# A change to a kernel

A Trainium2 kernel in raw Bass. Each change is traced through the code before it is run; then its result is given, and at the end why.

## The inputs

From the reference program:

~~~python
kernel_name = 'mk_dlrm_tower_d1_rec_r8_e1c05f'
~~~

The reference program's inputs, by name, type and shape:

~~~text
dense_ctx: float32 [2048, 16]
ids: int32 [2048, 40]
tbl_0: float32 [12500, 64]
tbl_1: float32 [1000, 64]
tbl_2: float32 [1250, 64]
tbl_3: float32 [1000, 64]
tbl_4: float32 [12500, 64]
tbl_5: float32 [12500, 64]
tbl_6: float32 [1250, 64]
tbl_7: float32 [1250, 64]
tbl_8: float32 [12500, 64]
tbl_9: float32 [1250, 64]
tbl_10: float32 [125000, 64]
tbl_11: float32 [125000, 64]
tbl_12: float32 [1000, 64]
tbl_13: float32 [12500, 64]
tbl_14: float32 [1250, 64]
tbl_15: float32 [12500, 64]
tbl_16: float32 [12500, 64]
tbl_17: float32 [12500, 64]
tbl_18: float32 [1000, 64]
tbl_19: float32 [12500, 64]
tbl_20: float32 [1250, 64]
tbl_21: float32 [12500, 64]
tbl_22: float32 [1250, 64]
tbl_23: float32 [1000, 64]
tbl_24: float32 [1000, 64]
tbl_25: float32 [12500, 64]
tbl_26: float32 [12500, 64]
tbl_27: float32 [12500, 64]
tbl_28: float32 [1000, 64]
tbl_29: float32 [1250, 64]
tbl_30: float32 [1000, 64]
tbl_31: float32 [1250, 64]
tbl_32: float32 [1000, 64]
tbl_33: float32 [12500, 64]
tbl_34: float32 [1250, 64]
tbl_35: float32 [1000, 64]
tbl_36: float32 [12500, 64]
tbl_37: float32 [1250, 64]
tbl_38: float32 [1250, 64]
tbl_39: float32 [1250, 64]
W_top1: float32 [796, 512]
b_top1: float32 [512]
W_top2: float32 [512, 256]
b_top2: float32 [256]
W_top3: float32 [256, 1]
L0_rec_param: float32 [64, 780, 64]
~~~

## The kernel

This version passes the check below.

~~~python
import numpy as np
import concourse.bass as bass
import concourse.mybir as mybir
FIELDS, E, BATCH, DENSE = 40, 64, 2048, 16
H1, H2 = 512, 256
P = 128
B = 512
CHUNKS = BATCH // B
ROWT = B // P
KP = FIELDS // 2
TILES = [(k, i) for k in range(KP) for i in range(2 * k + 1)]
NT = len(TILES)
NP = NT // 2
WT = 4
NW = NT // WT
ZT = 64
NZ = -(-NT // ZT)
LAST_ROWS_FREE = 8
G_SLOTS, Q_SLOTS, W_SLOTS, T_SLOTS, R_SLOTS = 10, 4, 5, 3, 6
W_ON_VECTOR = (1, 3)
W_ON_POOL = tuple(s for s in range(W_SLOTS) if s not in W_ON_VECTOR)
SUMS = 2
LAG = 2
def pair_index(i, j):
    return i * FIELDS - i * (i + 1) // 2 + j - i - 1
def z_row(t, half):
    block, u = divmod(t, ZT)
    return block * P + 32 * (u % 4) + 2 * (u // 4) + half
EARLY_K = 4
EARLY_W = 4
def prep_at(k):
    return (k * k - 12) // 2
def low_at(k):
    return min(prep_at(k) + 2, k * k // 2)
def build(nc, dense_t, ids, tables, w_tiles, w1, b1, w2, b2, w3, y):
    from contextlib import ExitStack
    f32, f32r, i32 = mybir.dt.float32, mybir.dt.float32r, mybir.dt.int32
    ALU, ACT = mybir.AluOpType, mybir.ActivationFunctionType
    with ExitStack() as ctx:
        def sb(name, shape, dt=f32):
            return ctx.enter_context(nc.sbuf_tensor(name, shape, dt))
        def sem(name):
            return ctx.enter_context(nc.semaphore(name))
        ids_all = sb("ids_all", [P, BATCH // P, FIELDS], i32)
        ids_early = sb("ids_early", [P, ROWT, FIELDS // 2], i32)
        ids_late = sb("ids_late", [P, ROWT, FIELDS // 2], i32)
        rows = sb("rows", [P, G_SLOTS, ROWT, 2 * E])
        ident = sb("ident", [P, 8 + P])
        ones = sb("ones", [P, 62])
        q = sb("q", [P, Q_SLOTS, B])
        p = sb("p", [P, FIELDS - 1, B], f32r)
        w_raw = sb("w_raw", [P, W_SLOTS, WT * P])
        w_hi = sb("w_hi", [P, W_SLOTS, WT * P], f32r)
        w_lo = sb("w_lo", [P, W_SLOTS, WT * P], f32r)
        product = sb("product", [P, R_SLOTS, 2, B])
        z = sb("z", [P, NZ, B])
        h1 = product[:, 0:H1 // P // 2, :, :].rearrange("p s h b -> p (s h) b")
        dense_sb = sb("dense_sb", [DENSE, B])
        w1_sb = sb("w1_sb", [P, NZ, H1])
        w2_sb = sb("w2_sb", [P, H1 // P, H2])
        w3_sb = sb("w3_sb", [P, H2 // P])
        b1_sb = sb("b1_sb", [P, H1 // P])
        b2_sb = sb("b2_sb", [P, H2 // P])
        h2 = z[:, 0:H2 // P, :]
        y_sb = sb("y_sb", [1, B])
        t_ps = ctx.enter_context(nc.psum_tensor("t_ps", [P, T_SLOTS, 2, B], f32))
        z_ps = ctx.enter_context(nc.psum_tensor("z_ps", [P, B], f32))
        x_ps = ctx.enter_context(nc.psum_tensor("x_ps", [P, B], f32))
        ids_in = sem("ids_in")
        layers_in = sem("layers_in")
        dense_in = sem("dense_in")
        y_out = sem("y_out")
        ident_ready = sem("ident_ready")
        ones_ready = sem("ones_ready")
        ids_ready = sem("ids_ready")
        lookups_begun = sem("lookups_begun")
        raw_in = [sem(f"raw_in{s}") for s in range(W_SLOTS)]
        rows_in = [sem(f"rows_in{s}") for s in range(G_SLOTS)]
        x_ready = sem("x_ready")
        lo_vector = sem("lo_vector")
        lo_pool = sem("lo_pool")
        FREE_X, FREE_V, FREE_P, FREE_L = G_SLOTS, len(W_ON_VECTOR), len(W_ON_POOL), 2
        e_hi = sem("e_hi")
        e_ready = sem("e_ready")
        hi_ready = sem("hi_ready")
        t_ready = sem("t_ready")
        product_ready = sem("product_ready")
        summed = sem("summed")
        z_ready = sem("z_ready")
        layer_ps = sem("layer_ps")
        layer_sb = sem("layer_sb")
        PIECES = H1 // P + H2 // P + 1
        block = ctx.enter_context(nc.Block())
        def lo_of(g):
            turn, s = divmod(g, W_SLOTS)
            if s in W_ON_VECTOR:
                return lo_vector, len(W_ON_VECTOR) * KW, len(W_ON_VECTOR) * turn + W_ON_VECTOR.index(s), FREE_V
            return lo_pool, len(W_ON_POOL) * KW, len(W_ON_POOL) * turn + W_ON_POOL.index(s), FREE_P
        def layer_bank(piece):
            return t_ps[:, piece // 2 % T_SLOTS, piece % 2, :]
        KW = NW // W_SLOTS
        @block.sync
        def _(sp):
            sp.dma_start(ids_all[:], ids.rearrange("(t p) f -> p t f", p=P)).then_inc(ids_in, 16)
            def load_granules(c, j):
                for s in range(W_SLOTS):
                    free, _, n, _ = lo_of(s)
                    per_turn = len(W_ON_VECTOR) if s in W_ON_VECTOR else len(W_ON_POOL)
                    sp.wait_ge(free, c * (per_turn * KW) + j * per_turn + (n + 1))
                    col = j * (W_SLOTS * WT * P) + s * WT * P
                    for half in range(2):
                        sp.dma_start(w_raw[64 * half:64 * half + 64, s, :], w_tiles[:, bass.ds(col, WT * P)])\
                          .then_inc(raw_in[s], 16)
            load_granules(0, 0)
            sp.dma_start(w1_sb[:], w1).then_inc(layers_in, 16)
            sp.dma_start(b1_sb[:], b1).then_inc(layers_in, 16)
            sp.dma_start(w2_sb[:], w2).then_inc(layers_in, 16)
            sp.dma_start(b2_sb[:], b2).then_inc(layers_in, 16)
            sp.dma_start(w3_sb[:], w3).then_inc(layers_in, 16)
            with sp.Fori(1, KW) as j:
                load_granules(0, j)
            with sp.Fori(1, CHUNKS) as c:
                with sp.Fori(0, KW) as j:
                    load_granules(c, j)
        @block.gpsimd
        def _(pool):
            def copy_ids(c, late, nth):
                dst = ids_late if late else ids_early
                src = ids_all[:, bass.ds(c * ROWT, ROWT), (FIELDS // 2) * late:(FIELDS // 2) * (late + 1)]
                nc.gpsimd.tensor_copy(dst[:], src).then_inc(ids_ready, 1)
                pool.wait_ge(ids_ready, nth)
                pool.sem_inc(lookups_begun, 1)
            def lookup(c, k, m):
                t, h = divmod(m, 2)
                if m == 0:
                    pool.wait_ge(x_ready, c * KP + (k + 1))
                    pool.sem_inc(lookups_begun, 1)
                late, col = divmod(2 * k + h, FIELDS // 2)
                idx = (ids_late if late else ids_early)[:, t, col:col + 1]
                nc.gpsimd.indirect_dma_start(
                    rows[:, k % G_SLOTS, t, h * E:(h + 1) * E], None, tables[2 * k + h],
                    bass.IndirectOffsetOnAxis(idx, axis=0)).then_inc(rows_in[k % G_SLOTS], 16)
            def low_weights(c, g):
                s = g % W_SLOTS
                pool.wait_ge(hi_ready, c * NW + (g + 1))
                nc.gpsimd.tensor_tensor(w_lo[:, s, :], w_raw[:, s, :], w_hi[:, s, :].bitcast(f32),
                                        ALU.subtract).then_inc(lo_pool, 1)
            def lookup_at(k, m, first):
                if first:
                    return 0 if k < 4 else max(k * k // 2 - 12, 4 * k - 15) if k < 9 else 7 * k - 36 + m
                return (k - KP // 2) * 10 + m if k >= KP // 2 else -1
            def chunk(c, first, last):
                for n in range(NP):
                    if n == 0 and not first:
                        copy_ids(c, 1, c * 2 + 2)
                    if n == NP // 2 and not last:
                        copy_ids(c + 1, 0, c * 2 + 3)
                    for k in range(KP):
                        for m in range(2 * ROWT):
                            if lookup_at(k, m, first) == n:
                                lookup(c, k, m)
                            if k < KP // 2 and not last and NP // 2 + (8 if first else 10) * k + m == n:
                                lookup(c + 1, k, m)
                        if first and n == 0 and k < 2:
                            for g in FIRST_LOWS[k]:
                                low_weights(c, g)
                    for g in range(NW):
                        if g % W_SLOTS in W_ON_POOL and max(0, 2 * g - 5) == n and not (first and g < 3):
                            low_weights(c, g)
            FIRST_LOWS = [[g for g in gs if g in W_ON_POOL] for gs in ((0,), (1, 2))]
            pool.wait_ge(ids_in, 16)
            copy_ids(0, 0, 1)
            copy_ids(0, 1, 2)
            pool.sem_inc(lo_pool, FREE_P)
            nc.gpsimd.memset(ident[:], 0.0).then_inc(ident_ready, 1)
            pool.wait_ge(ident_ready, 1)
            nc.gpsimd.affine_select(out=ident[:], in_=ident[:], compare_op=ALU.not_equal, fill=1.0, base=8,
                                    pattern=[[-1, 8 + P]], channel_multiplier=1).then_inc(ident_ready, 1)
            pool.wait_ge(ident_ready, 2)
            chunk(0, True, False)
            with pool.Fori(1, CHUNKS - 1) as c:
                chunk(c, False, False)
            chunk(CHUNKS - 1, False, True)
        @block.scalar
        def _(act):
            def high_parts(c, k):
                act.wait_ge(x_ready, c * KP + (FREE_X + k + 1))
                if k >= Q_SLOTS:
                    act.wait_ge(product_ready, c * NP + (k - Q_SLOTS + 1) ** 2 // 2 + 1)
                x = x_ps[:, :]
                nc.scalar.copy(p[0:64, 2 * k, :], x[0:64, :])
                if 2 * k + 1 < FIELDS - 1:
                    nc.scalar.copy(p[64:128, 2 * k + 1, :], x[64:128, :])
                nc.scalar.copy(q[:, k % Q_SLOTS, :], x).then_inc(e_hi, 1)
            def high_weights(c, g):
                s = g % W_SLOTS
                if g >= W_SLOTS:
                    act.wait_ge(t_ready, c * NP + 2 * (g - W_SLOTS) + 2)
                act.wait_ge(raw_in[s], c * (32 * KW) + 32 * (g // W_SLOTS + 1))
                nc.scalar.copy(w_hi[:, s, :], w_raw[:, s, :]).then_inc(hi_ready, 1)
            def keep_z(c, block_):
                act.wait_ge(summed, c * NP + min((block_ + 1) * ZT // 2, NP))
                nc.scalar.copy(z[:, block_, :], z_ps[:, :]).then_inc(z_ready, 1)
            def chunk(c, first, last):
                act.dma_start(dense_sb[:], dense_t[:, bass.ds(c * B, B)]).then_inc(dense_in, 16)
                for n in range(NP):
                    if n == NP // 2 and not first:
                        act.wait_ge(y_out, c * 16)
                    for k in range(EARLY_K, KP):
                        if prep_at(k) == n:
                            high_parts(c, k)
                    for g in range(EARLY_W, NW):
                        if max(0, 2 * g - 6) == n:
                            high_weights(c, g)
                    for blk in range(NZ - 1):
                        if (blk + 1) * ZT // 2 + LAG == n:
                            keep_z(c, blk)
                keep_z(c, NZ - 1)
                if not last:
                    for g in range(EARLY_W):
                        high_weights(c + 1, g)
                act.wait_ge(layers_in, 80)
                for m in range(H1 // P):
                    if not last:
                        high_parts(c + 1, m)
                    act.wait_ge(layer_ps, c * PIECES + (m + 1))
                    nc.scalar.activation(h1[:, m, :], layer_bank(m), ACT.Relu, bias=b1_sb[:, m:m + 1])\
                      .then_inc(layer_sb, 1)
                for m in range(H2 // P):
                    act.wait_ge(layer_ps, c * PIECES + (H1 // P + m + 1))
                    nc.scalar.activation(h2[:, m, :], layer_bank(H1 // P + m), ACT.Relu, bias=b2_sb[:, m:m + 1])\
                      .then_inc(layer_sb, 1)
                act.wait_ge(layer_ps, c * PIECES + PIECES)
                nc.scalar.copy(y_sb[:], layer_bank(PIECES - 1)[0:1, :]).then_inc(layer_sb, 1)
                act.wait_ge(layer_sb, c * PIECES + (FREE_L + PIECES))
                act.dma_start(y[:, bass.ds(c * B, B)], y_sb[:]).then_inc(y_out, 16)
            act.sem_inc(layer_sb, FREE_L)
            for g in range(EARLY_W):
                high_weights(0, g)
            for k in range(EARLY_K):
                high_parts(0, k)
            chunk(0, True, False)
            with act.Fori(1, CHUNKS - 1) as c:
                chunk(c, False, False)
            chunk(CHUNKS - 1, False, True)
            act.wait_ge(y_out, CHUNKS * 16)
        @block.vector
        def _(dve):
            def low_parts(c, k):
                dve.wait_ge(e_hi, c * KP + (k + 1))
                x = x_ps[:, :]
                last = nc.vector.tensor_tensor(p[64:128, 2 * k, :], x[0:64, :], p[0:64, 2 * k, :].bitcast(f32),
                                               ALU.subtract)
                if 2 * k + 1 < FIELDS - 1:
                    last = nc.vector.tensor_tensor(p[0:64, 2 * k + 1, :], x[64:128, :],
                                                   p[64:128, 2 * k + 1, :].bitcast(f32), ALU.subtract)
                last.then_inc(e_ready, 1)
            def low_weights(c, g):
                s = g % W_SLOTS
                dve.wait_ge(hi_ready, c * NW + (g + 1))
                nc.vector.tensor_tensor(w_lo[:, s, :], w_raw[:, s, :], w_hi[:, s, :].bitcast(f32),
                                        ALU.subtract).then_inc(lo_vector, 1)
            def products(c, n):
                k0, k1 = TILES[2 * n][0], TILES[2 * n + 1][0]
                if n >= R_SLOTS:
                    dve.wait_ge(summed, c * NP + (n - R_SLOTS + 1))
                dve.wait_ge(t_ready, c * NP + (n + 1))
                out, t = product[:, n % R_SLOTS, :, :], t_ps[:, n % T_SLOTS, :, :]
                if k0 == k1:
                    both = q[:, k0 % Q_SLOTS:k0 % Q_SLOTS + 1, :].to_broadcast([P, 2, B])
                    nc.vector.tensor_tensor(out, t, both, ALU.mult).then_inc(product_ready, 1)
                else:
                    nc.vector.tensor_tensor(out[:, 0, :], t[:, 0, :], q[:, k0 % Q_SLOTS, :], ALU.mult)
                    nc.vector.tensor_tensor(out[:, 1, :], t[:, 1, :], q[:, k1 % Q_SLOTS, :], ALU.mult)\
                      .then_inc(product_ready, 1)
            dve.sem_inc(lo_vector, FREE_V)
            nc.vector.memset(ones[:], 0.0).then_inc(ones_ready, 1)
            dve.wait_ge(ones_ready, 1)
            nc.vector.memset(ones[0:64, 30:31], 1.0).then_inc(ones_ready, 1)
            nc.vector.memset(ones[64:128, 31:32], 1.0).then_inc(ones_ready, 1)
            def chunk(c, last):
                for n in range(NP):
                    for k in range(EARLY_K, KP):
                        if low_at(k) == n:
                            low_parts(c, k)
                    for g in range(NW):
                        if g % W_SLOTS in W_ON_VECTOR and max(0, 2 * g - 5) == n:
                            low_weights(c, g)
                    products(c, n)
                if not last:
                    for k in range(EARLY_K):
                        low_parts(c + 1, k)
            for k in range(EARLY_K):
                low_parts(0, k)
            with dve.Fori(0, CHUNKS - 1) as c:
                chunk(c, False)
            chunk(CHUNKS - 1, True)
        @block.tensor
        def _(pe):
            def transpose_rows(c, k):
                if k >= 1:
                    pe.wait_ge(e_ready, c * KP + k)
                pe.wait_ge(rows_in[k % G_SLOTS],
                           c * (KP // G_SLOTS * 128) + 128 * (k // G_SLOTS + 1))
                for t in range(ROWT):
                    last = nc.tensor.transpose(x_ps[:, t * P:(t + 1) * P],
                                               rows[:, k % G_SLOTS, t, :], ident[:, 8:8 + P])
                last.then_inc(x_ready, 1)
            def multiply(c, n):
                g = 2 * n // WT
                if 2 * n % WT == 0:
                    done, per_chunk, nth, start = lo_of(g)
                    pe.wait_ge(done, c * per_chunk + (start + nth + 1))
                if n >= T_SLOTS:
                    pe.wait_ge(product_ready, c * NP + (n - T_SLOTS + 1))
                for h in range(2):
                    k, i = TILES[2 * n + h]
                    if i == 0:
                        pe.wait_ge(e_ready, c * KP + (k + 1))
                    w = slice((2 * n + h) % WT * P, ((2 * n + h) % WT + 1) * P)
                    nc.tensor.matmul(t_ps[:, n % T_SLOTS, h, :], w_lo[:, g % W_SLOTS, w], p[:, i, :],
                                     start=True, stop=False)
                    last = nc.tensor.matmul(t_ps[:, n % T_SLOTS, h, :], w_hi[:, g % W_SLOTS, w], p[:, i, :],
                                            start=False, stop=True)
                last.then_inc(t_ready, 1)
            def sum_features(c, n):
                if 2 * n == (NZ - 1) * ZT:
                    pe.wait_ge(dense_in, c * 16 + 16)
                pe.wait_ge(product_ready, c * NP + (n + 1))
                for h in range(2):
                    blk, u = divmod(2 * n + h, ZT)
                    group, s = u % 4, u // 4
                    if u == 0 and blk >= 1:
                        pe.wait_ge(z_ready, c * NZ + blk)
                    last_of_group = min(ZT, NT - blk * ZT) // 4 - 1
                    last = nc.tensor.matmul(z_ps[32 * group:32 * group + 32, :],
                                            ones[:, 30 - 2 * s:62 - 2 * s], product[:, n % R_SLOTS, h, :],
                                            start=(s == 0), stop=(s == last_of_group))
                    if blk == NZ - 1 and u == 0:
                        nc.tensor.matmul(z_ps[0:32, :], ident[0:DENSE, 0:32], dense_sb[:, :],
                                         start=False, stop=False)
                last.then_inc(summed, 1)
            def layer(c, first_piece, pieces, weights, x, kt, early):
                for m in range(pieces):
                    piece = first_piece + m
                    if early:
                        transpose_rows(c + 1, m)
                    for j in range(kt):
                        if first_piece > 0 and m == 0:
                            pe.wait_ge(layer_sb, c * PIECES + (FREE_L + first_piece - kt + j + 1))
                        last = nc.tensor.matmul(layer_bank(piece), weights[:, j, m * P:(m + 1) * P],
                                                x[:, j, :], start=(j == 0), stop=(j == kt - 1))
                    last.then_inc(layer_ps, 1)
            pe.sem_inc(x_ready, FREE_X)
            pe.wait_ge(ident_ready, 2)
            pe.wait_ge(ones_ready, 3)
            def chunk(c, last):
                pe.wait_ge(layer_sb, c * PIECES + FREE_L)
                for n in range(NP):
                    for k in range(EARLY_K, KP):
                        if prep_at(k) == n:
                            transpose_rows(c, k)
                    multiply(c, n)
                    if (n - LAG + 1) % SUMS == 0 and n - LAG + 1 >= SUMS:
                        for s in range(n - LAG + 1 - SUMS, n - LAG + 1):
                            sum_features(c, s)
                for n in range((NP - LAG) // SUMS * SUMS, NP):
                    sum_features(c, n)
                pe.wait_ge(layers_in, 80)
                pe.wait_ge(z_ready, c * NZ + NZ)
                layer(c, 0, H1 // P, w1_sb, z, NZ, not last)
                layer(c, H1 // P, H2 // P, w2_sb, h1, H1 // P, False)
                for j in range(H2 // P):
                    pe.wait_ge(layer_sb, c * PIECES + (FREE_L + PIECES - H2 // P + j))
                    mm = nc.tensor.matmul(layer_bank(PIECES - 1)[0:1, :], w3_sb[:, j:j + 1], h2[:, j, :],
                                          start=(j == 0), stop=(j == H2 // P - 1))
                mm.then_inc(layer_ps, 1)
            for k in range(EARLY_K):
                transpose_rows(0, k)
            with pe.Fori(0, CHUNKS - 1) as c:
                chunk(c, False)
            chunk(CHUNKS - 1, True)
def kernel(**inputs):
    import concourse.bacc as bacc
    from concourse.bass_utils import run_bass_kernel_spmd
    a = {n: np.asarray(v) for n, v in inputs.items()}
    param = a["L0_rec_param"]
    w_tiles = np.zeros((E, NT, 2, E), param.dtype)
    w1 = np.zeros((NZ * P, H1), a["W_top1"].dtype)
    for t, (k, i) in enumerate(TILES):
        for half in range(2):
            if i < 2 * k + half:
                w_tiles[:, t, half] = param[:, pair_index(i, 2 * k + half)].T
                w1[z_row(t, half)] = a["W_top1"][pair_index(i, 2 * k + half)]
    at = (NZ - 1) * P + LAST_ROWS_FREE
    w1[at:at + DENSE] = a["W_top1"][FIELDS * (FIELDS - 1) // 2:]
    def by_partition(x):
        return np.ascontiguousarray(x.reshape(-1, P, x.shape[-1]).transpose(1, 0, 2))
    arrays = {
        "dense_t": np.ascontiguousarray(a["dense_ctx"].T),
        "ids": np.ascontiguousarray(a["ids"]),
        "w_tiles": w_tiles.reshape(E, NT * P),
        "w1": by_partition(w1),
        "b1": np.ascontiguousarray(a["b_top1"].reshape(-1, P).T),
        "w2": by_partition(a["W_top2"]),
        "b2": np.ascontiguousarray(a["b_top2"].reshape(-1, P).T),
        "w3": np.ascontiguousarray(a["W_top3"].reshape(-1, P).T),
    }
    for f in range(FIELDS):
        arrays[f"tbl_{f}"] = np.ascontiguousarray(a[f"tbl_{f}"])
    nc = bacc.Bacc("TRN2", target_bir_lowering=False, num_devices=1)
    d = {n: nc.dram_tensor(n, v.shape, mybir.dt.from_np(v.dtype), kind="ExternalInput").ap()
         for n, v in arrays.items()}
    y = nc.dram_tensor("y", (1, BATCH), mybir.dt.float32, kind="ExternalOutput").ap()
    build(nc, d["dense_t"], d["ids"], [d[f"tbl_{f}"] for f in range(FIELDS)], d["w_tiles"],
          d["w1"], d["b1"], d["w2"], d["b2"], d["w3"], y)
    r = run_bass_kernel_spmd(nc, [arrays], core_ids=[0])
    return r.results[0]["y"].reshape(BATCH, 1)
~~~

## The check

Each version is built for the chip and then run in the instruction-level simulator with its race detector on. The run must end, and the outputs must be finite and agree with the reference within bounds. A version can fail by a data race, a semaphore race, a deadlock, NaN or inf, wrong values, a read of memory that it has not written, or a refusal by the build. The simulator fills memory that was never written with NaN and refuses most reads of bytes that still belong to an earlier tile. The race detector takes semaphore waits and drains, with what follows from them, as order. Queue order serves between TensorE's matmuls and transposes, except in the row-tile case below; on another engine it does not order a compute instruction's write after an earlier compute instruction's read, whatever the distance. It also counts as data races, when nothing orders them, two engines on one PSUM bank and 32-partition quadrant, reads included; two matmuls from different row tiles of one tiling mode into one bank and quadrant; and two Pool instructions in which different Q7 cores both read or both write the same 16 partitions, the cores being counted from each operand's start partition. A wait on an engine's compute instruction covers its earlier compute instructions. Most reads of SBUF or PSUM bytes last written under another tensor's name are refused, padding included.

## Change 1, to the kernel above

~~~diff
--- before.py
+++ after.py
@@ -27,7 +27,7 @@
     block, u = divmod(t, ZT)
     return block * P + 32 * (u % 4) + 2 * (u // 4) + half
 EARLY_K = 4
-EARLY_W = 4
+EARLY_W = 3
 def prep_at(k):
     return (k * k - 12) // 2
 def low_at(k):
@@ -101,7 +101,8 @@
         KW = NW // W_SLOTS
         @block.sync
         def _(sp):
-            sp.dma_start(ids_all[:], ids.rearrange("(t p) f -> p t f", p=P)).then_inc(ids_in, 16)
+            by_row = ids.rearrange("(t p) f -> p t f", p=P)
+            sp.dma_start(ids_early[:], by_row[:, 0:ROWT, 0:FIELDS // 2]).then_inc(ids_in, 16)
             def load_granules(c, j):
                 for s in range(W_SLOTS):
                     free, _, n, _ = lo_of(s)
@@ -112,12 +113,16 @@
                         sp.dma_start(w_raw[64 * half:64 * half + 64, s, :], w_tiles[:, bass.ds(col, WT * P)])\
                           .then_inc(raw_in[s], 16)
             load_granules(0, 0)
+            sp.dma_start(ids_late[:], by_row[:, 0:ROWT, FIELDS // 2:FIELDS]).then_inc(ids_in, 16)
+            with sp.Fori(1, KW // 2) as j:
+                load_granules(0, j)
+            sp.dma_start(ids_all[:], by_row).then_inc(ids_in, 16)
             sp.dma_start(w1_sb[:], w1).then_inc(layers_in, 16)
             sp.dma_start(b1_sb[:], b1).then_inc(layers_in, 16)
             sp.dma_start(w2_sb[:], w2).then_inc(layers_in, 16)
             sp.dma_start(b2_sb[:], b2).then_inc(layers_in, 16)
             sp.dma_start(w3_sb[:], w3).then_inc(layers_in, 16)
-            with sp.Fori(1, KW) as j:
+            with sp.Fori(KW // 2, KW) as j:
                 load_granules(0, j)
             with sp.Fori(1, CHUNKS) as c:
                 with sp.Fori(0, KW) as j:
@@ -151,10 +156,15 @@
                 return (k - KP // 2) * 10 + m if k >= KP // 2 else -1
             def chunk(c, first, last):
                 for n in range(NP):
+                    if first and n == lookup_at(KP // 2, 0, True):
+                        pool.wait_ge(ids_in, 32)
+                        pool.sem_inc(lookups_begun, 1)
                     if n == 0 and not first:
-                        copy_ids(c, 1, c * 2 + 2)
+                        copy_ids(c, 1, c * 2)
                     if n == NP // 2 and not last:
-                        copy_ids(c + 1, 0, c * 2 + 3)
+                        if first:
+                            pool.wait_ge(ids_in, 48)
+                        copy_ids(c + 1, 0, c * 2 + 1)
                     for k in range(KP):
                         for m in range(2 * ROWT):
                             if lookup_at(k, m, first) == n:
@@ -168,15 +178,14 @@
                         if g % W_SLOTS in W_ON_POOL and max(0, 2 * g - 5) == n and not (first and g < 3):
                             low_weights(c, g)
             FIRST_LOWS = [[g for g in gs if g in W_ON_POOL] for gs in ((0,), (1, 2))]
-            pool.wait_ge(ids_in, 16)
-            copy_ids(0, 0, 1)
-            copy_ids(0, 1, 2)
             pool.sem_inc(lo_pool, FREE_P)
             nc.gpsimd.memset(ident[:], 0.0).then_inc(ident_ready, 1)
             pool.wait_ge(ident_ready, 1)
             nc.gpsimd.affine_select(out=ident[:], in_=ident[:], compare_op=ALU.not_equal, fill=1.0, base=8,
                                     pattern=[[-1, 8 + P]], channel_multiplier=1).then_inc(ident_ready, 1)
             pool.wait_ge(ident_ready, 2)
+            pool.wait_ge(ids_in, 16)
+            pool.sem_inc(lookups_begun, 1)
             chunk(0, True, False)
             with pool.Fori(1, CHUNKS - 1) as c:
                 chunk(c, False, False)
~~~

### Trace

1. Hunks in order.
 - `EARLY_W` goes from 4 to 3. This moves `high_weights` of g=3 on ScalarE and touches `w_hi` slot 3, `raw_in[3]` and `hi_ready`.
 - The first SP load now writes `ids_early` (fields 0:20, rows of chunk 0) and adds 16 to `ids_in`.
 - A load of `ids_late` follows `load_granules(0, 0)`. `ids_all` is loaded after granule turns 1..9, and the layer weights follow it. Turns 10..19 come last.
 - On Pool, `wait_ge(ids_in, 32)` is added at n = `lookup_at(10, 0, True)`, and `wait_ge(ids_in, 48)` at n=100 of chunk 0. The `ids_ready` counts drop by 2.
 - On Pool, the opening `wait_ge(ids_in, 16)` and two copies go. A `wait_ge(ids_in, 16)` now stands after the `ident` work, so `sem_inc(lo_pool, FREE_P)` comes before it.

2. Constants: KP=20, NT=400, NP=200, NW=100, KW=20, KP//2=10, W_SLOTS=5, FREE_P=3, FREE_V=2.

3. `EARLY_W = 3`. `range(3, 100)` with `max(0, 2 * g - 6) == n` puts g=3 at n=0, g=4 at n=2 and g=99 at n=192. Each g therefore occurs once and in order, and `hi_ready` reaches c*100+g+1 as before. In chunk 0 ScalarE does g=0,1,2, then high_parts 0..3, then g=3. VectorE asks for g=3 at n=1, since 2*3-5=1, after `products(0, 0)`. PE needs granule 3 only at n=6. Does ScalarE need anything from PE before g=3? In chunk 0 high_parts 0..3 need `x_ready` 11..14, and the transposes between them wait for `e_ready` from `low_parts(0, k)`. VectorE runs those before its chunk, so there is no cycle.

4. Chunk c+1 of the same hunk: g=3 carries no `t_ready` wait because g < 5. Can the write of `w_hi` slot 3 meet reads by granule 98 of chunk c? ScalarE has passed `keep_z(c, NZ - 1)`, whose `summed` wait is c*200+200. `sum_features(c, 199)` is issued on PE after the last multiply, so all multiplies are covered. The low parts of granule 98 precede those multiplies through `lo_vector`. VectorE, at n=1 of c+1, waits for a ScalarE copy that comes after the layer activations of chunk c. Those need PE's layers, and `products` of chunk c+1 has no part in them. The question closes.

5. `ids_ready` counts. Chunk 0, n=100: `copy_ids(1, 0, 1)`, first increment, value 1. Chunk 1, n=0: `copy_ids(1, 1, 2)`, value 2. Chunk 1, n=100: `copy_ids(2, 0, 3)`, value 3. Chunk 3, n=0: nth=6, the sixth increment. They all agree.

6. Write after read on the id buffers. At n=100 `ids_early` is overwritten for chunk 1. The last chunk-0 lookups that read it are k=9, h=1 (field 19). `lookup(0, 19, 0)` falls at 7*19-36=97 and waits for `x_ready` >= 20, which is 10 free plus transposes 0..9. Each of those transposes waited on the full 128 of `rows_in`, so the gathers have ended. For `ids_late`, overwritten at n=0 of chunk 1, `lookup(1, 9, 0)` at n=100+72=172 waits for `x_ready` >= 30, meaning all 20 transposes. Both reuses are ordered.

7. First use of `ids_late`: k=10, m=0 is at 70-36=34, and k=9 uses field 19 at most. The new wait stands at the top of n=34, ahead of the lookup loop, so every late lookup comes after it.

8. Can the wait for 32 be met by `ids_all`'s increments? SP reaches `ids_all` after `load_granules(0, 9)`. For slot 4 (a Pool slot, n=2) that asks for `lo_pool` >= 27+3=30, which is FREE_P plus 27 lows. The 27th Pool low is g=44, issued at n=2*44-5=83. Pool has passed its n=34 wait by then, so the third load is issued strictly after it. The 32 can only be the first two loads.

9. The wait for 48 at n=100 takes the full total of all three loads. SP needs lows up to n=83 on Pool, and VectorE lows through g=43 at n=81. None of these sits behind the n=100 wait, so SP is not blocked. The layer weights are issued afterwards, and `wait_ge(layers_in, 80)` still takes all five.

10. Same question for the 16. SP issues `ids_early`, then `load_granules(0, 0)`, then `ids_late`, both id loads on `ids_in`. What holds `ids_late` back until Pool has passed `pool.wait_ge(ids_in, 16)`? The granule waits at c=0, j=0 are `lo_pool` >= 1, 2, 3 for slots 0, 2, 4 and `lo_vector` >= 1, 2 for slots 1, 3. `pool.sem_inc(lo_pool, FREE_P)` supplies the 3, and Pool now runs it ahead of the `ids_in` wait. `dve.sem_inc(lo_vector, FREE_V)` supplies the 2 at VectorE's start. All five waits can pass with no id data landed.

11. Is there another order? SP waits on nothing else before `ids_late`; `raw_in` is waited on only by ScalarE. In the old code one load fed `ids_in`, and the wait stood ahead of the `lo_pool` increment. Now `ids_early` and `ids_late` are both in flight, with increments 16 + 16 on one semaphore. The Trainium skill's DMA page says completion is not FIFO per issuing engine, and that two DMAs in flight sharing one semaphore let a wait pass on a mixture of their increments. Being on one SP queue therefore does not help.

12. Consequence: the threshold of 16 can be met by part of each, while `ids_early` is still landing. Pool then runs `lookup(0, 0, 0)`, whose index is `ids_early[:, 0, 0:1]`. The `ident` memset and affine_select before the wait give elapsed time but no ordering. The `lookups_begun` increment after the wait has no waiter, so it holds nothing back.

13. Operands. `by_row[:, 0:4, 0:20]` into a [128, 4, 20] int32 tile matches in shape and dtype and stays within the DMA rules. `ids_late` and `ids_early` are written under their own names. Nothing grows in SBUF.

14. Weighing. The counts, the moved granule copy, the 32 and 48 waits and the buffer reuse all hold. The open place is the wait for 16, which the increments of two unordered loads can meet on any schedule. The same looseness could be called a data race on `ids_early`, but its root is the shared `ids_in` count. In time order the first load would likely land first, so values and NaN are a lesser risk. The forecast is a semaphore race at `pool.wait_ge(ids_in, 16)`.

Verdict before the run: it fails with a semaphore race (chance of passing: 10 in 100).

### Result

The version failed with a semaphore race.

~~~text
SemaphoreRace: SP (I-68) increments semaphore 100:ids_in from 16 to 32 and is not ordered after Pool (I-268)'s wait for it >= 16, which can be met by SP (I-52) (incremented it to 16) and also by this update: on hardware the wait may pass after either.
~~~

## Trying a fix

Steps 10 and 11 found it: SP I-52 loads `ids_early`, SP I-68 loads `ids_late`, and I-68's increment of `ids_in` from 16 to 32 is unordered with Pool I-268's wait for 16. Repair: count `ids_late` on its own semaphore, so the early `lo_pool` increment can stay.

~~~diff
--- before.py
+++ after.py
@@ -68,4 +68,5 @@
         x_ps = ctx.enter_context(nc.psum_tensor("x_ps", [P, B], f32))
         ids_in = sem("ids_in")
+        ids_late_in = sem("ids_late_in")
         layers_in = sem("layers_in")
         dense_in = sem("dense_in")
@@ -114,5 +115,5 @@
                           .then_inc(raw_in[s], 16)
             load_granules(0, 0)
-            sp.dma_start(ids_late[:], by_row[:, 0:ROWT, FIELDS // 2:FIELDS]).then_inc(ids_in, 16)
+            sp.dma_start(ids_late[:], by_row[:, 0:ROWT, FIELDS // 2:FIELDS]).then_inc(ids_late_in, 16)
             with sp.Fori(1, KW // 2) as j:
                 load_granules(0, j)
@@ -158,5 +159,5 @@
                 for n in range(NP):
                     if first and n == lookup_at(KP // 2, 0, True):
-                        pool.wait_ge(ids_in, 32)
+                        pool.wait_ge(ids_late_in, 16)
                         pool.sem_inc(lookups_begun, 1)
                     if n == 0 and not first:
@@ -164,5 +165,5 @@
                     if n == NP // 2 and not last:
                         if first:
-                            pool.wait_ge(ids_in, 48)
+                            pool.wait_ge(ids_in, 32)
                         copy_ids(c + 1, 0, c * 2 + 1)
                     for k in range(KP):
~~~

`ids_late_in` has one load and one wait for its full 16. On `ids_in`, the `ids_all` load follows SP's wait for `lo_pool` >= 30 in `load_granules(0, 9)`, which needs Pool lows issued after the wait for 16, so it cannot race. The wait at n=100 drops to 32, the new total. One more semaphore is a small cost. The remaining risk is a hidden fault in the `EARLY_W` move, whose counts and order hold. Chance of passing: 93 in 100.

The patched version passed the check.

The run confirms that, with `ids_late` counted on `ids_late_in`, the version passes with the early `lo_pool` increment and `EARLY_W = 3` kept; it was not run on a chip. The patch cures the fault and gives up no overlap, only one more semaphore. `ids_in` still counts two loads, but `ids_all` is ordered after the wait for 16. No hunk was tested alone.

## Why change 1 failed

The deciding rule, which the message applies, is that a further increment which could also meet a wait must be ordered after it, or after the increments that the wait counted. Before the change one load fed `ids_in`, so no second increment existed.

A chip could be harmed (not run). The Trainium skill's DMA page says completion is not FIFO per issuing engine. `lookup(0, 0, 0)` could then use indices in `ids_early` that have not landed.

The trace in hindsight. The forecast was right. Step 10 decided it, by showing that the five granule waits pass without Pool reaching its wait. Steps 11 and 12 added the DMA rule and the exposed reader.

Recounted: slot 4 of turn 9 asks `lo_pool` for 30, so 27 lows, the last g=44 at n=83, after the wait at n=34. The `ids_ready` counts run 1, 2, 3 up to 6 in chunk 3.

The patched version keeps those copy counts, the placement of the `ids_late` and `ids_all` loads and `EARLY_W = 3`. Its pass supports steps 3 to 7 and, in step 9, that SP is not blocked. It no longer has the thresholds of 32 for the first two loads and 48 for all three on a shared `ids_in`, so step 8's conclusion about the 32 and the 48 of step 9 rest on the recount. Step 8's count for turn 9 still matters: it helps to order `ids_all` after the wait for 16. No step rested on left-out lines.

To carry over. When one load is split into several on the same semaphore, check for each partial threshold that the increment of every later load is ordered after that wait, or after the increments that the wait counted; queue order on SP gives neither.
